# A change to a kernel

A Trainium2 kernel in raw Bass. Each change is traced through the code before it is run; then its result is given, and at the end why.

## The kernel

This version passes the check below. Parts that the changes do not touch are left out, as marked.

~~~python
import numpy as np
from concourse import mybir
from concourse.alu_op_type import AluOpType as ALU
F32 = mybir.dt.float32
BF16 = mybir.dt.bfloat16
F16 = mybir.dt.float16
ACT = mybir.ActivationFunctionType
P = 128
B, DIM, IMG = 8, 256, 64
DINNER, DSTATE, HEADS = 512, 64, 8
HD = DINNER // HEADS
HH = HEADS // 2
HALF = DINNER // 2
# ... lines 14 to 20 stand in the diff
CH = TOK // P
GPB = IMG // ROWS
# ... lines 23 to 29 stand in the diff
NPR = 4
# ... lines 31 to 50 stand in the diff
    def __init__(self, j, i):
        self.j, self.i = j, i
# ... lines 53 to 57 left out
    def known(self):
# ... lines 59 to 87 left out
def build(nc, x, w_in, ln_w, ln_b, conv_w, conv_b, conv_bc, a_log, d_skip, dt_bias, rms_w, w_out, out):
    from contextlib import ExitStack
    with ExitStack() as ctx:
        def sb(name, shape, dt=F32):
            return ctx.enter_context(nc.sbuf_tensor(name, [P, *shape], dt))
        sem = {k: ctx.enter_context(nc.semaphore(k)) for k in PER}
        dma = {k: [ctx.enter_context(nc.semaphore(f"{k}{r}")) for r in range(2)]
               for k in ("x_loaded", "xr_loaded", "out_stored", "hi_placed", "mid_placed", "lo_placed")}
# ... lines 96 to 107 stand in the diff
        u_ps = bank("u_ps", 2)
        a_ps, m_ps, d_ps, t_ps, y_ps, s_ps = (bank(n) for n in ("a_ps", "m_ps", "d_ps", "t_ps", "y_ps", "s_ps"))
        w_sb = sb("w_sb", [2, KT, DPROJ], F16)
        wo_sb = sb("wo_sb", [2, XT, DIM], F16)
        lnw_sb, lnb_sb = sb("lnw_sb", [KT]), sb("lnb_sb", [KT])
        cw_sb, cb_sb = sb("cw_sb", [UT, NT]), sb("cb_sb", [UT])
# ... lines 114 to 124 stand in the diff
        acc = sb("acc", [UT, RING, IMG])
        pr = sb("pr", [NPR, ROWS, IMG])
        xs = sb("xs", [2, XT, TOK])
        bt, ct = sb("bt", [2, TOK]), sb("ct", [2, 2, TOK])
        z = sb("z", [2, CH, DINNER])
        room = z[:].rearrange("p s c d -> p (s c d)")
# ... lines 131 to 147 stand in the diff
            return dec[:, n.j % 4, lo:lo + w]
        gm_btok = sb("gm_btok", [2, P + DSTATE])
        gm, btok = gm_btok[:, :, 0:P], gm_btok[:, :, P:P + DSTATE]
        xdt, xd, dx = sb("xdt", [2, DINNER]), sb("xd", [2, DINNER]), sb("dx", [2, DINNER])
        yb = sb("yb", [CH, DINNER])
        junk = sb("junk", [DINNER], BF16)
        rms = sb("rms", [2, 3])
        ynt = sb("ynt", [2, 2, XT, TOK], F16)
        st, sd = sb("st", [2, HALF]), sb("sd", [HALF])
        block = ctx.enter_context(nc.Block())
        def count(name, n, k=None):
            per = PER[name]
            k = per - 1 if k is None else k
            if n.known is not None:
                return max(n.known * per + k + 1, 0)
            assert n.j * per + k >= 0, (name, n.j, k)
            return n.i * (GPB * per) + (n.j * per + k + 1)
        def chunk(n, c):
            return (n + c // CH, c % CH)
        def at_a(t, c):
            return chunk(t - 2, c - 1)
        def at_b(t, c):
            return chunk(t - 2, c - 2)
        def at_c(t, c):
            return chunk(t - 2, c - 3)
        def landed(n):
            if n.known is not None and n.known < 0:
                return 0
# ... lines 176 to 183 stand in the diff
            return ap.rearrange("p (h d) -> p h d", h=h)
        def per_head(ap, w=HD, h=HEADS):
            return ap.unsqueeze(2).to_broadcast([P, h, w])
        def u_bank(t, m):
            return (3 * t.j + m) % 2
        A_USES = (("z", -2, 1, "z_ready", 1), ("z", -2, 3, "z_ready", 3), ("u", 0, 3, "tap_made", NT - 1),
                  ("u", 0, 4, "tap_made", 2 * NT - 1))
        M_USES = (("z", -2, 0, "z_ready", 0), ("z", -2, 2, "z_ready", 2), ("dt", 0, 0, "dt_biased", 0),
# ... lines 192 to 204 left out
        def _(sp):
# ... lines 206 to 217 left out
            def step(t):
                load(t + 3)
                n = t - 2
                if n.exists:
                    sp.wait_ge(dma["out_stored"][(n - 2).j % 2], landed(n - 2))
                    sp.dma_start(xr[:, n.j % 2], image(x, n)).then_inc(dma["xr_loaded"][n.j % 2], 16)
                n = t - 1
                if n.exists:
                    for name, ready, a in (("hi_placed", "acs_hi", 0), ("mid_placed", "acs_mid", 1),
# ... lines 227 to 235 stand in the diff
                    sp.dma_start(image(out, n), xr[:, n.j % 2]).then_inc(dma["out_stored"][n.j % 2], 16)
            steps(sp, step)
            for stored in dma["out_stored"]:
                sp.wait_ge(stored, GROUPS // 2 * 16)
        @block.tensor
# ... lines 241 to 257 stand in the diff
                    pe.wait_ge(dma["x_loaded"][n.j % 2], landed(n))
                    bank_free(pe, M_USES, t, "mean")
                    for k in range(KT):
                        last = pe.matmul(m_ps[:, 0, :], mean_w[:], xb[:, n.j % 2, k, :], start=k == 0, stop=k == KT - 1)
                    last.then_inc(sem["mean_done"], 1)
# ... lines 263 to 265 left out
                    pe.wait_ge(sem["squared"], count("squared", n))
# ... lines 267 to 270 left out
            def project_u(t, m):
                if t.exists:
                    if m == 0:
                        pe.wait_ge(sem["xn_ready"], count("xn_ready", t))
                    if m in VT:
                        before, q = (t, m - 2) if m >= 2 else (t - 1, m + 1)
                        pe.wait_ge(sem["conv_step"], count("conv_step", before, NT * q + NT - 1))
                        dst = u_ps[:, u_bank(t, m), :]
                    else:
                        bank_free(pe, A_USES, t, "u", m)
# ... lines 281 to 290 stand in the diff
                    dst = a_ps if c % 2 else m_ps
# ... lines 292 to 301 stand in the diff
                    for c in range(CH):
                        for i, (a, b) in enumerate(SPLIT):
                            for k in range(KT):
                                last = pe.matmul(m_ps[:, 0, c * HEADS:(c + 1) * HEADS],
                                                 xn[:, t.j % 4, b, k, c * P:(c + 1) * P],
                                                 w_sb[:, a, k, DPROJ - HEADS:],
                                                 start=i + k == 0, stop=i == len(SPLIT) - 1 and k == KT - 1)
                    last.then_inc(sem["dt_done"], 1)
# ... lines 310 to 312 left out
                    pe.wait_ge(sem["da_ready"], count("da_ready", n))
# ... lines 314 to 323 left out
            def project_out(t, m):
                n = t - 3
                if n.exists:
# ... lines 327 to 329 left out
                    for i, (a, b) in enumerate(SPLIT):
                        for k in range(XT):
                            last = pe.matmul(m_ps[:, 0, :], wo_sb[:, a, k, m * P:(m + 1) * P], ynt[:, n.j % 2, b, k, :],
                                             start=i + k == 0, stop=i == len(SPLIT) - 1 and k == XT - 1)
                    last.then_inc(sem["o_done"], 1)
            def exponents(t, c, j):
                n, k = at_a(t, c)
                if not n.exists:
                    return
                tok = slice(k * P, (k + 1) * P)
                if k == 0 and j == 0:
                    for name in ("hi_placed", "mid_placed", "lo_placed"):
# ... lines 342 to 353 stand in the diff
                    return
                tok = slice(k * P, (k + 1) * P)
                if k == 0:
                    pe.wait_ge(sem["conv_ready"], count("conv_ready", n))
                if n.known == 0 and k == 1:
                    pe.wait_ge(sem["gb_ready"], count("gb_ready", n, k - 1))
                pe.wait_ge(sem["s_ready"], count("s_ready", n, k - 2))
                pe.matmul(s_ps[:, 0, 0:P], bt[:, n.j % 2, tok], ct[:, 0, n.j % 2, tok], start=True, stop=True)
                pe.transpose(s_ps[:, 0, P:2 * P], bt[:, n.j % 2, tok], ident[:]).then_inc(sem["gb_done"], 1)
# ... lines 363 to 367 left out
                    pe.wait_ge(sem["conv_ready"], count("conv_ready", n, XT - 1))
# ... lines 369 to 379 left out
                pe.wait_ge(sem["s_ready"], count("s_ready", n, k - 1))
# ... lines 381 to 390 left out
                pe.wait_ge(sem["m_ready"], count("m_ready", n, 2 * k + 1))
# ... lines 392 to 400 left out
                pe.wait_ge(sem["xd_ready"], count("xd_ready", n, k))
                m, q = at_a(t, c)
                if m.exists:
                    pe.wait_ge(sem["gb_ready"], count("gb_ready", m, q))
                pe.wait_ge(sem["s_ready"], count("s_ready", n, k - 1))
# ... lines 406 to 408 left out
                last.then_inc(sem["state_done"], 1)
# ... lines 410 to 413 left out
                pe.wait_ge(sem["yn_ready"], count("yn_ready", n, k))
# ... lines 415 to 459 left out
        @block.scalar
        def _(act):
# ... lines 462 to 468 stand in the diff
                    act.wait_ge(sem["centered"], count("centered", n))
                    act.wait_ge(sem["var_done"], count("var_done", n - 1))
                    act.activation(sq[:], xc[:], ACT.Square).then_inc(sem["squared"], 1)
            def rstd_of(t):
                n = t + 2
# ... lines 474 to 481 stand in the diff
                n = t + 1
# ... lines 483 to 488 stand in the diff
                if n.exists:
                    act.wait_ge(sem["dt_biased"], count("dt_biased", n))
                    v, a = dtv[:, n.j % 4], dta[:, n.j % 4]
                    act.activation(a, v, ACT.Abs).then_inc(sem["dt_abs"], 1)
                    act.activation(v, v, ACT.Relu).then_inc(sem["dt_pos"], 1)
                    act.wait_ge(sem["dt_abs"], count("dt_abs", n))
                    act.activation(a, a, ACT.Exp, scale=-1.0).then_inc(sem["dt_exp"], 1)
                    act.wait_ge(sem["dt_exp"], count("dt_exp", n))
                    act.activation(a, a, ACT.Ln, bias=1.0).then_inc(sem["dt_log"], 1)
            def decays(t):
                n = t - 1
                if n.exists:
                    act.wait_ge(sem["decay_done"], count("decay_done", n))
                    act.activation(dec[:, n.j % 4], m_ps[:, 0, 0:64 + CH * HH],
                                   ACT.Exp).then_inc(sem["dec_ready"], 1)
                    for placed in dma["hi_placed"]:
                        act.wait_ge(placed, placed_all(n - 1))
                    act.wait_ge(sem["d_done"], count("d_done", n - 2))
                    act.activation(pieces[0:CH * HEADS, 0, :], m_ps[0:CH * HEADS, 0, P:2 * P], ACT.Copy).then_inc(
                        sem["acs_hi"], 1)
            def split_mid(t):
                n = t - 1
                if n.exists:
                    act.wait_ge(sem["acs_rest"], count("acs_rest", n))
                    for placed in dma["mid_placed"]:
# ... lines 514 to 526 stand in the diff
                    act.wait_ge(sem["d_done"], count("d_done", n, 2 * k + j))
                    act.activation(d_ps[:, 0, :], d_ps[:, 0, :], ACT.Exp).then_inc(sem["e_ready"], 1)
            def rms_of(t, c):
                n, k = at_c(t, c)
                if n.exists:
                    act.wait_ge(sem["y_gated"], count("y_gated", n, k))
                    act.wait_ge(sem["yn_ready"], count("yn_ready", n, k - 2))
                    act.wait_ge(sem["ss_ready"], count("ss_ready", n, k - 1))
                    act.activation(junk[:], yb[:, k, :], ACT.Square,
                                   accum_out=rms[:, k % 2, 0:1]).then_inc(sem["ss_ready"], 1)
                    act.wait_ge(sem["ss_ready"], count("ss_ready", n, k))
                    act.activation(rms[:, k % 2, 1:2], rms[:, k % 2, 0:1], ACT.Ln,
                                   bias=EPS / YSCALE ** 2, scale=1.0 / (DINNER * YSCALE ** 2)).then_inc(sem["rms_log"], 1)
# ... lines 540 to 545 stand in the diff
                    act.wait_ge(sem["yt_done"], count("yt_done", n, k))
                    if k == 0:
                        act.wait_ge(sem["o_done"], count("o_done", n - 2))
                    act.activation(ynt[:, n.j % 2, 0, :, k * P:(k + 1) * P],
                                   t_ps[:, 0, :].rearrange("p (j q) -> p j q", j=XT),
                                   ACT.Copy).then_inc(sem["yt_hi"], 1)
# ... lines 552 to 554 left out
                    act.wait_ge(sem["z_done"], count("z_done", n, c))
                    act.wait_ge(sem["y_gated"], count("y_gated", n - 2, c))
                    act.activation(z[:, n.j % 2, c, :], (a_ps if c % 2 else m_ps)[:, 0, :], ACT.Silu,
                                   scale=unscale[:, 0:1]).then_inc(sem["z_ready"], 1)
# ... lines 559 to 564 left out
                        act.wait_ge(sem["conv_step"], count("conv_step", after_conv(n), NT * m + NT - 1))
# ... lines 566 to 569 left out
                                   ACT.Silu, bias=cb_sb[:, m:m + 1]).then_inc(sem["conv_ready"], 1)
# ... lines 571 to 580 left out
                                       ACT.Silu, bias=bias).then_inc(sem["conv_ready"], 1)
            def to_exp(t):
                act.preload_act_table_set("natural_log_exp_and_others")
            def taps(t, lo, hi):
# ... lines 585 to 587 left out
                for q in range(lo, hi):
# ... lines 589 to 595 left out
                        act.wait_ge(sem["u_done"], count("u_done", t, U_ORDER.index(m)))
                        for r, nr, o in segments(g, dy):
                            last = act.activation(acc[:, m, o:o + nr, :], src[:, r:r + nr, :], ACT.Copy, scale=w)
                    else:
                        add = (NT - 1) * a + i - 1
                        act.wait_ge(sem["tap_added"], count("tap_added", t, add - NPR))
                        if i == 1 and g == 0:
                            act.activation(acc[:, m, 0, :], src[:, 0, :], ACT.Copy, scale=w)
                        r = segments(g, dy)[0][0]
                        nr = sum(s[1] for s in segments(g, dy))
                        last = act.activation(pr[:, add % NPR, r:r + nr, u0:u1], src[:, r:r + nr, u0:u1],
                                              ACT.Copy, scale=w)
                    last.then_inc(sem["tap_made"], 1)
# ... lines 609 to 617 stand in the diff
                        silu_bc(t)
                        turned(t, c)
                        for k in range(CH):
# ... lines 621 to 640 left out
                        taps(t, 16, 18)
            steps(act, step)
# ... lines 643 to 712 stand in the diff
                if n.exists:
                    dve.wait_ge(sem["mean_done"], count("mean_done", n))
                    dve.wait_ge(sem["xn_ready"], count("xn_ready", n - 1))
                    dve.tensor_tensor(xc[:], xb[:, n.j % 2],
                                      m_ps[:, 0, :].unsqueeze(1).to_broadcast([P, KT, TOK]),
                                      ALU.subtract).then_inc(sem["centered"], 1)
            def dt_bias_add(t):
                n = t
                if n.exists:
# ... lines 722 to 728 stand in the diff
                if n.exists:
                    dve.wait_ge(sem["xt_done"], count("xt_done", n, k))
                    dve.wait_ge(sem["xd_ready"], count("xd_ready", n, k - 2))
                    dve.wait_ge(sem["ydiag_done"], count("ydiag_done", n, k - 2))
                    dve.tensor_tensor(heads(xdt[:, k % 2, :]), heads(t_ps[:, 0, :]),
                                      per_head(dt[:, n.j % 4, k, :]), ALU.mult).then_inc(sem["xdt_ready"], 1)
            def x_skip(t, c):
                n, k = at_a(t, c)
                if n.exists:
# ... lines 738 to 743 stand in the diff
                    dve.wait_ge(sem["e_ready"], count("e_ready", n, 2 * k + j))
# ... lines 745 to 753 stand in the diff
                    dve.wait_ge(sem["yoff_done"], count("yoff_done", n, k))
                    dve.wait_ge(sem["yt_done"], count("yt_done", n, k - 4))
                    dve.tensor_tensor(heads(yb[:, k, :]), heads(y_ps[:, 0, :]),
                                      per_head(decay(n, 0, k)), ALU.mult).then_inc(sem["yoff_scaled"], 1)
# ... lines 758 to 761 left out
                    dve.wait_ge(sem["yd_added"], count("yd_added", n, k))
# ... lines 763 to 767 left out
                    dve.wait_ge(sem["acs_hi"], count("acs_hi", n))
                    dve.wait_ge(sem["acs_lo"], count("acs_lo", n - 1))
                    dve.tensor_tensor(rest[0:CH * HEADS, :], m_ps[0:CH * HEADS, 0, P:2 * P],
                                      pieces[0:CH * HEADS, 0, :], ALU.subtract).then_inc(sem["acs_rest"], 1)
# ... lines 772 to 774 left out
                    dve.wait_ge(sem["state_done"], count("state_done", n, k))
                    dve.wait_ge(sem["s_decayed"], count("s_decayed", n, k))
                    dve.tensor_tensor(st[:, k % 2, :], sd[:], s_ps[:, 0, 0:HALF], ALU.add).then_inc(sem["s_ready"], 1)
# ... lines 778 to 780 left out
                    dve.wait_ge(sem["yt_hi"], count("yt_hi", n, k))
# ... lines 782 to 791 left out
                                             ALU.mult, ALU.add).then_inc(sem["out_ready"], 1)
            def convolve(t, lo, hi):
# ... lines 794 to 796 left out
                for q in range(lo, hi):
# ... lines 798 to 802 left out
                    if i == 0:
                        dve.wait_ge(sem["u_done"], count("u_done", t, U_ORDER.index(m)))
                        dve.wait_ge(sem["conv_ready"], count("conv_ready", t - 3, m))
                        for r, nr, o in segments(g, dy):
                            last = dve.tensor_scalar(acc[:, m, o:o + nr, :], src[:, r:r + nr, :], w, None, ALU.mult)
                    else:
                        dve.wait_ge(sem["conv_step"], count("conv_step", t, q - 1))
                        for r, nr, o in segments(g, dy):
                            if i == 1 and g == 0:
                                dve.tensor_scalar(acc[:, m, 0, :], src[:, 0, :], w, None, ALU.mult)
                                r, nr, o = r + 1, nr - 1, o + 1
                            dst = acc[:, m, o:o + nr, o0:o1]
                            last = dve.scalar_tensor_tensor(dst, src[:, r:r + nr, u0:u1], w, dst, ALU.mult, ALU.add)
                    last.then_inc(sem["conv_step"], 1)
# ... lines 817 to 822 stand in the diff
                    x_skip(t, c)
                    convolve(t, *((0, 0), (7, 8), (14, 15), (21, 22))[c])
# ... lines 825 to 844 left out
        def _(pool):
# ... lines 846 to 852 stand in the diff
            pool.wait_ge(const_ready, 5)
            pool.affine_select(out=ident[:], in_=ident[:], compare_op=ALU.is_equal, fill=0.0, base=0,
                               pattern=[[-1, P]], channel_multiplier=1).then_inc(const_ready, 1)
            pool.affine_select(out=tri[:], in_=tri[:], compare_op=ALU.is_ge, fill=0.0, base=0,
                               pattern=[[1, P]], channel_multiplier=-1).then_inc(const_ready, 1)
            pool.affine_select(out=after[:], in_=after[:], compare_op=ALU.is_gt, fill=0.0, base=0,
                               pattern=[[-1, P]], channel_multiplier=1).then_inc(const_ready, 1)
# ... lines 860 to 893 stand in the diff
                n = t + 1
                if n.exists:
                    pool.wait_ge(sem["rstd_ready"], count("rstd_ready", n))
                    product(xc[:], xc[:], rstd[:].unsqueeze(1).to_broadcast([P, KT, TOK]), "xc_scaled")
            def xn_lower(t):
                n = t + 1
                if n.exists:
                    pool.wait_ge(sem["xn_hi"], count("xn_hi", n))
# ... lines 902 to 905 left out
                    pool.wait_ge(sem["dt_log"], count("dt_log", n))
                    product(dt[:, n.j % 4], dtv[:, n.j % 4], dta[:, n.j % 4], "dt_ready", ALU.add)
                    pool.wait_ge(sem["dt_ready"], count("dt_ready", n))
# ... lines 909 to 914 left out
                    pool.wait_ge(sem["acs_mid"], count("acs_mid", n))
# ... lines 916 to 928 left out
                    pool.wait_ge(sem["state_done"], count("state_done", n, k - 2))
                    product(heads(xd[:, k % 2, :]), heads(xdt[:, k % 2, :]), per_head(decay(n, 1, k)),
                            "xd_ready")
            def decayed_state(t, c):
                n, k = at_b(t, c)
                if n.exists:
                    pool.wait_ge(sem["s_ready"], count("s_ready", n, k - 1))
                    start = n.j % GPB == 0 and k == 0
                    s = zeros[:, 0:HALF] if start else st[:, (k - 1) % 2, :]
                    product(heads(sd[:], h=HH), heads(s, h=HH), per_head(decay(n, 2, k), h=HH), "s_decayed")
            def gate(t, c):
                n, k = at_b(t, c)
                if n.exists:
# ... lines 942 to 952 stand in the diff
                g = t.j % GPB
                for q in range(lo, hi):
                    a, i = divmod(q, NT - 1)
# ... lines 956 to 961 left out
                    for r, nr, o in segments(g, dy):
                        if i == 1 and g == 0:
                            r, nr, o = r + 1, nr - 1, o + 1
                        dst = acc[:, m, o:o + nr, o0:o1]
                        last = pool.tensor_tensor(dst, dst, pr[:, q % NPR, r:r + nr, u0:u1], ALU.add)
                    last.then_inc(sem["tap_added"], 1)
            def step(t):
                for c in range(CH):
                    decayed_state(t, c)
# ... lines 971 to 977 stand in the diff
                        xn_lower(t)
# ... lines 979 to 1013 left out
~~~

## The check

Each version is built for the chip and then run in the instruction-level simulator with its race detector on. The run must end, and the outputs must be finite and agree with the reference within bounds. A version can fail by a data race, a semaphore race, a deadlock, NaN or inf, wrong values, a read of memory that it has not written, or a refusal by the build. The simulator fills memory that was never written with NaN and refuses most reads of bytes that still belong to an earlier tile.

## Change 1, to the kernel above

~~~diff
--- before.py
+++ after.py
@@ -14,7 +14,6 @@
 KT = DIM // P
 UT = (DINNER + 2 * DSTATE) // P
 XT = DINNER // P
-NBIAS = DINNER + UT * P
 DPROJ = 2 * DINNER + 2 * DSTATE + HEADS
 ROWS = 8
 TOK = ROWS * IMG
@@ -23,7 +22,7 @@
 GROUPS = B * GPB
 RING = 32
 EPS = 1e-5
-CONSTS = 30
+CONSTS = 16
 VT = (0, 1, 2)
 AT = (3, 4)
 PIECES = 3
@@ -31,20 +30,18 @@
 TAPS = ((0, 1), (1, 1), (1, 0), (1, 2), (2, 1), (2, 0), (2, 2), (0, 0), (0, 2))
 NT = len(TAPS)
 U_ORDER = (0, 1, 3, 2, 4)
-XSCALE, YSCALE = 64.0, 32.0
-WMAX = 1024.0
+XMAX, WMAX, YSCALE = 1024.0, 1024.0, 32.0
 TINY = 1e-30
 SPLIT = ((0, 0), (0, 1), (1, 0))
-NEVER = -2.0 ** 100
 PER = dict(
     mean_done=1, var_done=1, u_done=UT, z_done=CH, dt_done=1, decay_done=1, xt_done=CH, gb_done=CH, d_done=2 * CH,
     ydiag_done=CH, yoff_done=CH, state_done=CH, yt_done=CH, o_done=2,
     centered=1, dt_biased=1, xdt_ready=CH, dx_ready=CH, yoff_scaled=CH, m_ready=2 * CH, y_summed=CH, ynt_ready=CH,
-    s_ready=CH, out_ready=2, conv_step=NT * len(VT), acs_rest=1,
-    squared=1, lnvar=1, rstd_ready=1, xn_hi=1, dt_abs=1, dt_pos=1, dt_exp=1, dt_log=1, dec_ready=1, acs_hi=1, acs_mid=1,
-    e_ready=2 * CH, gb_ready=CH, ss_ready=CH, rms_log=CH, rms_ready=CH, yt_hi=CH, z_ready=CH, conv_ready=UT + 2,
+    s_ready=CH, gb_ready=CH, out_ready=2, conv_step=NT * len(VT), acs_rest=1,
+    squared=1, lnvar=1, rstd_ready=1, xn_whole=1, xn_hi=1, dt_abs=1, dt_pos=1, dt_exp=1, dt_log=1, dec_ready=1, acs_hi=1, acs_mid=1,
+    e_ready=2 * CH, ss_ready=CH, yn_ready=CH, rms_log=CH, rms_ready=CH, yt_hi=CH, z_ready=CH, conv_ready=UT + 2,
     tap_made=NT * len(AT),
-    xc_scaled=1, xn_ready=1, dt_ready=1, da_ready=1, yd_added=CH, xd_ready=CH, s_decayed=CH, y_gated=CH, yn_ready=CH,
+    xc_scaled=1, xn_ready=1, dt_ready=1, da_ready=1, yd_added=CH, xd_ready=CH, s_decayed=CH, y_gated=CH,
     tap_added=(NT - 1) * len(AT), acs_lo=1,
 )
 class At:
@@ -96,12 +93,11 @@
         w_loaded = ctx.enter_context(nc.semaphore("w_loaded"))
         const_ready = ctx.enter_context(nc.semaphore("const_ready"))
         w_scaled = ctx.enter_context(nc.semaphore("w_scaled"))
-        bias_done = ctx.enter_context(nc.semaphore("bias_done"))
         w_peak = ctx.enter_context(nc.semaphore("w_peak"))
         w_peak_moved = ctx.enter_context(nc.semaphore("w_peak_moved"))
         w_step = ctx.enter_context(nc.semaphore("w_step"))
-        bias_ready = ctx.enter_context(nc.semaphore("bias_ready"))
-        bias_step = ctx.enter_context(nc.semaphore("bias_step"))
+        ln_step = ctx.enter_context(nc.semaphore("ln_step"))
+        sums_step = ctx.enter_context(nc.semaphore("sums_step"))
         a_exp = ctx.enter_context(nc.semaphore("a_exp"))
         def bank(name, n=1):
             return ctx.enter_context(nc.psum_tensor(name, [P, n, 512], F32))
@@ -114,11 +110,9 @@
         cbc_sb = sb("cbc_sb", [1])
         rms_sb = sb("rms_sb", [XT])
         alog_sb, a_sb, dsk_sb, dtb_sb = (sb(n, [HEADS]) for n in ("alog_sb", "a_sb", "dsk_sb", "dtb_sb"))
-        dtbias = sb("dtbias", [HEADS])
         mean_w, ones, ident, tri, after = (sb(n, [P]) for n in ("mean_w", "ones", "ident", "tri", "after"))
+        causal = sb("causal", [P + DSTATE])
         zeros = sb("zeros", [512])
-        ones_bf = sb("ones_bf", [512], BF16)
-        bias_rows = sb("bias_rows", [NBIAS], BF16)
         xb, xr = sb("xb", [2, KT, TOK]), sb("xr", [2, KT, TOK])
         xc, sq, rstd = sb("xc", [KT, TOK]), sb("sq", [KT, TOK]), sb("rstd", [TOK])
         xn = sb("xn", [4, 2, KT, TOK], F16)
@@ -131,17 +125,16 @@
         after_w, after_wo = KT * DPROJ, KT * DPROJ + XT * DIM
         w_raw = room[:, 0:after_w].rearrange("p (k d) -> p k d", k=KT)
         wo_raw = room[:, after_w:after_wo].rearrange("p (k d) -> p k d", k=XT)
-        lnb_bc = room[:, after_wo:after_wo + KT * P].rearrange("p (k q) -> p k q", k=KT)
-        bias_left = xs[:].rearrange("p s c d -> p (s c d)")[:, 0:NBIAS]
-        bias_piece = sb("bias_piece", [NBIAS], BF16)
-        peak, peaks = sb("peak", [3, 2]), sb("peaks", [3])
-        wscale, scale, unscale = sb("wscale", [2, 2]), sb("scale", [2]), sb("unscale", [2])
+        picks = sb("picks", [2 + HH])
+        peak, peaks = sb("peak", [3, 3]), sb("peaks", [4])
+        ln_abs, ln_s = sb("ln_abs", [2, KT]), sb("ln_s", [2, KT])
+        wscale, scale, unscale = sb("wscale", [2, 3]), sb("scale", [2]), sb("unscale", [2])
         dtv, dta, dt = (sb(n, [4, CH, HEADS]) for n in ("dtv", "dta", "dt"))
         da = sb("da", [2, P])
         dec = sb("dec", [4, 2 * CH * HEADS + CH * HH])
         rest, pieces = sb("rest", [P]), sb("pieces", [PIECES, P], BF16)
-        sums = sb("sums", [2, 2, TOK], BF16)
-        of_head_s, of_head_q = sb("of_head_s", [HEADS, P], BF16), sb("of_head_q", [HEADS, P], BF16)
+        sum_s = sb("sum_s", [2, 2, TOK], BF16)
+        sum_q = sb("sum_q", [2, CH, HH, P], BF16)
         em = sb("em", [2, HEADS, P])
         def decay(n, kind, k):
             lo, w = (2 * CH * HEADS + k * HH, HH) if kind == 2 else ((kind * CH + k) * HEADS, HEADS)
@@ -176,8 +169,8 @@
             return n.i * (GPB // 2 * 16) + 16 * (n.j // 2 + 1)
         def placed_all(n):
             if n.known is not None:
-                return max(n.known + 1, 0) * CH * 16
-            return n.i * (GPB * CH * 16) + (n.j + 1) * CH * 16
+                return max(n.known + 1, 0) * 2 * CH * 16
+            return n.i * (GPB * 2 * CH * 16) + (n.j + 1) * 2 * CH * 16
         def after_conv(n):
             return n + 1 if (n + 1).exists else n
         def heads(ap, w=HD, h=HEADS):
@@ -227,9 +220,14 @@
                                            ("lo_placed", "acs_lo", 2)):
                         sp.wait_ge(sem[ready], count(ready, n))
                         for c in range(CH):
-                            for side in range(2):
-                                sp.dma_start(sums[a * HEADS:(a + 1) * HEADS, side, n.j % 2, c * P:(c + 1) * P],
-                                             pieces[c * HEADS:(c + 1) * HEADS, a, :]).then_inc(dma[name][side], 16)
+                            for i in range(2):
+                                to, of = a * HEADS + i * HH, c * HEADS + i * HH
+                                sp.dma_start(sum_s[to:to + HH, i, n.j % 2, c * P:(c + 1) * P],
+                                             pieces[of:of + HH, a, :]).then_inc(dma[name][0], 16)
+                        for h in range(HEADS):
+                            to = (PIECES + a) * HEADS + h
+                            sp.dma_start(sum_q[to:to + 1, n.j % 2, :, h % HH, :],
+                                         pieces[h:CH * HEADS:HEADS, a, :]).then_inc(dma[name][1], 16)
                 n = t - 3
                 if n.exists:
                     sp.wait_ge(sem["out_ready"], count("out_ready", n))
@@ -241,17 +239,11 @@
         def _(pe):
             pe.wait_ge(const_ready, CONSTS)
             pe.wait_ge(w_loaded, 16 * 11)
-            pe.wait_ge(w_scaled, 1)
-            for lo, w, dst in ((0, DINNER, y_ps[:, 0, :]), (DINNER, 512, t_ps[:, 0, :]),
-                               (DINNER + 512, P + HEADS, s_ps[:, 0, 0:P + HEADS])):
-                for k in range(KT):
-                    last = pe.matmul(dst, lnb_bc[:, k, :], w_raw[:, k, lo:lo + w], start=k == 0, stop=k == KT - 1)
-            last.then_inc(bias_done, 1)
-            pe.wait_ge(w_peak, 5)
-            pe.transpose(m_ps[0:2, 0, 0:P], peak[:, 2, :], ident[:]).then_inc(w_peak_moved, 1)
-            pe.wait_ge(w_peak, 7)
-            pe.matmul(m_ps[:, 0, 0:2], ones[0:2, :], peaks[0:2, 1:3], start=True, stop=True).then_inc(w_peak_moved, 1)
-            pe.wait_ge(w_scaled, 4)
+            pe.wait_ge(w_peak, 6)
+            pe.transpose(m_ps[0:3, 0, 0:P], peak[:, 2, :], ident[:]).then_inc(w_peak_moved, 1)
+            pe.wait_ge(w_peak, 8)
+            pe.matmul(m_ps[:, 0, 0:3], ones[0:3, :], peaks[0:3, 1:4], start=True, stop=True).then_inc(w_peak_moved, 1)
+            pe.wait_ge(w_scaled, 2)
             def mean(t):
                 n = t + 2
                 if n.exists:
@@ -281,10 +273,10 @@
                         dst = a_ps[:, 0, :]
                     for i, (a, b) in enumerate(SPLIT):
                         for k in range(KT):
-                            pe.matmul(dst, w_sb[:, a, k, DINNER + m * P:DINNER + (m + 1) * P], xn[:, t.j % 4, b, k, :],
-                                      start=i + k == 0, stop=False)
-                    pe.matmul(dst, bias_rows[:, DINNER + m * P:DINNER + (m + 1) * P], ones_bf[:],
-                              start=False, stop=True).then_inc(sem["u_done"], 1)
+                            last = pe.matmul(dst, w_sb[:, a, k, DINNER + m * P:DINNER + (m + 1) * P],
+                                             xn[:, t.j % 4, b, k, :],
+                                             start=i + k == 0, stop=i == len(SPLIT) - 1 and k == KT - 1)
+                    last.then_inc(sem["u_done"], 1)
             def project_z(t, c):
                 n = t - 2
                 if n.exists:
@@ -292,10 +284,10 @@
                     bank_free(pe, A_USES if c % 2 else M_USES, t, "z", c)
                     for i, (a, b) in enumerate(SPLIT):
                         for k in range(KT):
-                            pe.matmul(dst[:, 0, :], xn[:, n.j % 4, b, k, c * P:(c + 1) * P], w_sb[:, a, k, 0:DINNER],
-                                      start=i + k == 0, stop=False)
-                    pe.matmul(dst[:, 0, :], ones_bf[:, 0:P], bias_rows[:, 0:DINNER],
-                              start=False, stop=True).then_inc(sem["z_done"], 1)
+                            last = pe.matmul(dst[:, 0, :], xn[:, n.j % 4, b, k, c * P:(c + 1) * P],
+                                             w_sb[:, a, k, 0:DINNER],
+                                             start=i + k == 0, stop=i == len(SPLIT) - 1 and k == KT - 1)
+                    last.then_inc(sem["z_done"], 1)
             def project_dt(t):
                 if t.exists:
                     bank_free(pe, M_USES, t, "dt")
@@ -342,12 +334,9 @@
                         for placed in dma[name]:
                             pe.wait_ge(placed, placed_all(n))
                 pe.wait_ge(sem["m_ready"], count("m_ready", n, 2 * k + j - 1))
-                pe.matmul(d_ps[:, 0, :], sums[:, 0, n.j % 2, tok],
-                          of_head_s[:, 4 * j:4 * j + 4, :].rearrange("p h q -> p (h q)"), start=True, stop=False)
-                for h in range(4):
-                    last = pe.matmul(d_ps[:, 0, h * P:(h + 1) * P], of_head_q[:, 4 * j + h, :],
-                                     sums[:, 1, n.j % 2, tok], start=False, stop=h == 3)
-                last.then_inc(sem["d_done"], 1)
+                pe.matmul(d_ps[:, 0, :], sum_s[:, j, n.j % 2, tok],
+                          sum_q[:, n.j % 2, k].rearrange("p h q -> p (h q)"),
+                          start=True, stop=True).then_inc(sem["d_done"], 1)
             def g_and_b(t, c):
                 n, k = at_a(t, c)
                 if not n.exists:
@@ -462,7 +451,7 @@
             act.wait_ge(w_loaded, 16 * 11)
             act.activation(a_sb[:], alog_sb[:], ACT.Exp).then_inc(a_exp, 1)
             act.wait_ge(const_ready, CONSTS)
-            act.wait_ge(w_scaled, 4)
+            act.wait_ge(w_scaled, 2)
             def square(t):
                 n = t + 2
                 if n.exists:
@@ -474,8 +463,7 @@
                 if n.exists:
                     act.wait_ge(sem["var_done"], count("var_done", n))
                     act.wait_ge(sem["xc_scaled"], count("xc_scaled", n - 1))
-                    act.activation(rstd[:], m_ps[:, 0, :], ACT.Ln,
-                                   bias=EPS / XSCALE ** 2, scale=1.0 / XSCALE ** 2).then_inc(sem["lnvar"], 1)
+                    act.activation(rstd[:], m_ps[:, 0, :], ACT.Ln, bias=EPS).then_inc(sem["lnvar"], 1)
                     act.wait_ge(sem["lnvar"], count("lnvar", n))
                     act.activation(rstd[:], rstd[:], ACT.Exp, scale=-0.5).then_inc(sem["rstd_ready"], 1)
             def xn_upper(t):
@@ -483,6 +471,11 @@
                 if n.exists:
                     act.wait_ge(sem["xc_scaled"], count("xc_scaled", n))
                     act.wait_ge(sem["z_done"], count("z_done", n - 4))
+                    for k in range(KT):
+                        last = act.activation(xc[:, k, :], xc[:, k, :], ACT.Identity, bias=ln_s[:, 1, k:k + 1],
+                                              scale=ln_s[:, 0, k:k + 1])
+                    last.then_inc(sem["xn_whole"], 1)
+                    act.wait_ge(sem["xn_whole"], count("xn_whole", n))
                     act.activation(xn[:, n.j % 4, 0], xc[:], ACT.Copy).then_inc(sem["xn_hi"], 1)
             def softplus(t):
                 n = t
@@ -514,13 +507,6 @@
                         act.wait_ge(placed, placed_all(n - 1))
                     act.activation(pieces[0:CH * HEADS, 1, :], rest[0:CH * HEADS, :], ACT.Copy).then_inc(
                         sem["acs_mid"], 1)
-            def small(t, c):
-                n, k = at_a(t, c)
-                if n.exists:
-                    act.wait_ge(sem["gb_done"], count("gb_done", n, k))
-                    act.wait_ge(sem["m_ready"], count("m_ready", n, 2 * (k - 2) + 1))
-                    act.wait_ge(sem["state_done"], count("state_done", n, k - 2))
-                    act.activation(gm_btok[:, k % 2, :], s_ps[:, 0, 0:P + DSTATE], ACT.Copy).then_inc(sem["gb_ready"], 1)
             def exps(t, c, j):
                 n, k = at_a(t, c)
                 if n.exists:
@@ -540,6 +526,12 @@
                     act.wait_ge(sem["rms_log"], count("rms_log", n, k))
                     act.activation(rms[:, k % 2, 2:3], rms[:, k % 2, 1:2], ACT.Exp, scale=-0.5).then_inc(
                         sem["rms_ready"], 1)
+            def normalise(t, c):
+                n, k = at_c(t, c)
+                if n.exists:
+                    act.wait_ge(sem["rms_ready"], count("rms_ready", n, k))
+                    act.activation(yb[:, k, :], yb[:, k, :], ACT.Copy, scale=rms[:, k % 2, 2:3]).then_inc(
+                        sem["yn_ready"], 1)
             def turned(t, c):
                 n, k = at_c(t, c)
                 if n.exists:
@@ -609,9 +601,9 @@
             def step(t):
                 for c in range(CH):
                     exps(t, c, 0)
-                    small(t, c)
                     rms_of(t, c)
                     exps(t, c, 1)
+                    normalise(t, c)
                     if c == 0:
                         for m in range(XT):
                             silu_x(t, m)
@@ -643,70 +635,69 @@
         @block.vector
         def _(dve):
             dve.wait_ge(w_loaded, 16 * 11)
-            for k in range(KT):
-                i = dve.tensor_copy(lnb_bc[:, k, :], lnb_sb[:, k:k + 1].to_broadcast([P, P]))
-            i.then_inc(w_scaled, 1)
-            dve.wait_ge(bias_done, 1)
-            for k in range(KT):
-                i = dve.tensor_scalar(w_raw[:, k, :], w_raw[:, k, :], lnw_sb[:, k:k + 1], None, ALU.mult)
-            i.then_inc(w_scaled, 1)
             for k in range(XT):
                 i = dve.tensor_scalar(wo_raw[:, k, :], wo_raw[:, k, :], rms_sb[:, k:k + 1], None, ALU.mult)
             i.then_inc(w_scaled, 1)
-            dve.tensor_copy(bias_left[:, 0:DINNER], y_ps[:, 0, :]).then_inc(bias_ready, 1)
-            dve.tensor_copy(bias_left[:, DINNER:DINNER + 512], t_ps[:, 0, :]).then_inc(bias_ready, 1)
-            dve.tensor_copy(bias_left[:, DINNER + 512:NBIAS], s_ps[:, 0, 0:P]).then_inc(bias_ready, 1)
-            dve.tensor_tensor(dtbias[:], dtb_sb[:], s_ps[:, 0, P:P + HEADS], ALU.add).then_inc(bias_ready, 1)
-            dve.wait_ge(w_scaled, 3)
+            for a, src in enumerate((lnw_sb, lnb_sb)):
+                i = dve.scalar_tensor_tensor(ln_abs[:, a, :], src[:], -1.0, src[:], ALU.mult, ALU.max)
+            i.then_inc(ln_step, 1)
+            dve.wait_ge(ln_step, 1)
+            dve.scalar_tensor_tensor(ln_abs[:, 0, :], ln_abs[:, 0, :], float(DIM) ** 0.5, ln_abs[:, 1, :],
+                                     ALU.mult, ALU.add).then_inc(ln_step, 1)
+            dve.wait_ge(ln_step, 2)
+            dve.tensor_reduce(peak[:, 2, 2:3], ln_abs[:, 0, :], mybir.AxisListType.X, ALU.max).then_inc(w_peak, 1)
+            dve.wait_ge(w_scaled, 1)
             for p, (lo, hi) in enumerate(((0, after_w), (after_w, after_wo))):
                 for a, op in enumerate((ALU.max, ALU.min)):
                     dve.tensor_reduce(peak[:, a, p:p + 1], room[:, lo:hi], mybir.AxisListType.X, op).then_inc(
                         w_peak, 1)
-            dve.wait_ge(w_peak, 4)
-            dve.scalar_tensor_tensor(peak[:, 2, :], peak[:, 1, :], -1.0, peak[:, 0, :], ALU.mult, ALU.max).then_inc(
-                w_peak, 1)
+            dve.wait_ge(w_peak, 5)
+            dve.scalar_tensor_tensor(peak[:, 2, 0:2], peak[:, 1, 0:2], -1.0, peak[:, 0, 0:2], ALU.mult,
+                                     ALU.max).then_inc(w_peak, 1)
             dve.wait_ge(w_peak_moved, 1)
-            dve.tensor_reduce(peaks[0:2, 0:1], m_ps[0:2, 0, 0:P], mybir.AxisListType.X, ALU.max).then_inc(w_peak, 1)
+            dve.tensor_reduce(peaks[0:3, 0:1], m_ps[0:3, 0, 0:P], mybir.AxisListType.X, ALU.max).then_inc(w_peak, 1)
             dve.wait_ge(const_ready, CONSTS)
-            dve.wait_ge(w_peak, 6)
-            dve.tensor_scalar(peaks[0:2, 1:3], ident[0:2, 0:2], peaks[0:2, 0:1], None, ALU.mult).then_inc(w_peak, 1)
+            dve.wait_ge(w_peak, 7)
+            dve.tensor_scalar(peaks[0:3, 1:4], ident[0:3, 0:3], peaks[0:3, 0:1], None, ALU.mult).then_inc(w_peak, 1)
+            taken = PIECES * HEADS
+            of_half = ident[:, taken:2 * taken].rearrange("p (a i h) -> p i a h", a=PIECES, i=2)
+            for i in range(2):
+                dve.tensor_reduce(picks[:, i:i + 1], of_half[:, i], mybir.AxisListType.XY, ALU.add).then_inc(sums_step, 1)
+            of_slot = ident[:, 0:taken].rearrange("p (a h) -> p h a", h=HH)
+            for h in range(HH):
+                dve.tensor_reduce(picks[:, 2 + h:3 + h], of_slot[:, h], mybir.AxisListType.X, ALU.add).then_inc(sums_step, 1)
+            dve.wait_ge(sums_step, 2 + HH)
+            for i in range(2):
+                dve.tensor_scalar(sum_s[:, i].rearrange("p k (c q) -> p (k c) q", q=P),
+                                  ones[:].unsqueeze(1).to_broadcast([P, 2 * CH, P]), picks[:, i:i + 1], None,
+                                  ALU.mult).then_inc(sums_step, 1)
+            for h in range(HH):
+                dve.tensor_scalar(sum_q[:, :, :, h, :].rearrange("p k c q -> p (k c) q"),
+                                  ones[:].unsqueeze(1).to_broadcast([P, 2 * CH, P]), picks[:, 2 + h:3 + h], -1.0,
+                                  ALU.mult, ALU.mult).then_inc(sums_step, 1)
             dve.wait_ge(w_peak_moved, 2)
-            dve.tensor_scalar(wscale[:, 0], m_ps[:, 0, 0:2], 1.0 / WMAX, TINY, ALU.mult, ALU.max).then_inc(w_step, 1)
+            dve.tensor_scalar(wscale[:, 0], m_ps[:, 0, 0:3], 1.0 / WMAX, TINY, ALU.mult, ALU.max).then_inc(w_step, 1)
             dve.wait_ge(w_step, 1)
             dve.reciprocal(wscale[:, 1], wscale[:, 0]).then_inc(w_step, 1)
             dve.wait_ge(w_step, 2)
-            for p, by in enumerate((XSCALE, YSCALE)):
-                i = dve.tensor_scalar(scale[:, p:p + 1], wscale[:, 1, p:p + 1], by, None, ALU.mult)
+            dve.tensor_tensor(unscale[:, 0:1], wscale[:, 0, 0:1], wscale[:, 0, 2:3], ALU.mult)
+            dve.tensor_scalar(unscale[:, 1:2], wscale[:, 0, 1:2], 1.0 / YSCALE, None, ALU.mult)
+            for a, src in enumerate((lnw_sb, lnb_sb)):
+                i = dve.tensor_scalar(ln_s[:, a, :], src[:], wscale[:, 1, 2:3], None, ALU.mult)
             i.then_inc(w_step, 1)
             dve.wait_ge(w_step, 3)
-            dve.reciprocal(unscale[:], scale[:]).then_inc(w_step, 1)
-            dve.wait_ge(w_step, 4)
             for p, (raw, dst) in enumerate(((w_raw, w_sb), (wo_raw, wo_sb))):
                 dve.tensor_scalar(raw, raw, wscale[:, 1, p:p + 1], None, ALU.mult).then_inc(w_step, 1)
+                dve.wait_ge(w_step, 4 + 3 * p)
+                dve.tensor_copy(dst[:, 0], raw).then_inc(w_step, 1)
                 dve.wait_ge(w_step, 5 + 3 * p)
-                dve.tensor_copy(dst[:, 0], raw).then_inc(w_step, 1)
-                dve.wait_ge(w_step, 6 + 3 * p)
                 dve.tensor_tensor(dst[:, 1], raw, dst[:, 0], ALU.subtract).then_inc(w_step, 1)
-            dve.wait_ge(bias_ready, 4)
-            dve.tensor_scalar(bias_left, bias_left, scale[:, 0:1], None, ALU.mult).then_inc(bias_step, 1)
-            for a in range(PIECES):
-                dve.wait_ge(bias_step, 3 * a + 1)
-                dve.tensor_copy(bias_piece[:], bias_left).then_inc(bias_step, 1)
-                dve.wait_ge(bias_step, 3 * a + 2)
-                dve.tensor_tensor(bias_left, bias_left, bias_piece[:], ALU.subtract).then_inc(bias_step, 1)
-                if a == 0:
-                    i = dve.tensor_scalar(bias_rows[:], bias_piece[:], ident[:, a:a + 1], None, ALU.mult)
-                else:
-                    i = dve.scalar_tensor_tensor(bias_rows[:], bias_piece[:], ident[:, a:a + 1], bias_rows[:],
-                                                 ALU.mult, ALU.add)
-                i.then_inc(bias_step, 1)
-            dve.wait_ge(bias_step, 3 * PIECES + 1)
             dve.tensor_scalar(cw_sb[:].rearrange("p m a -> p (m a)"), cw_sb[:].rearrange("p m a -> p (m a)"),
                               unscale[:, 0:1], None, ALU.mult).then_inc(w_step, 1)
+            dve.wait_ge(a_exp, 1)
+            dve.tensor_scalar(a_sb[:], a_sb[:], -1.0, None, ALU.mult).then_inc(w_step, 1)
             dve.wait_ge(w_step, 11)
-            dve.wait_ge(a_exp, 1)
-            dve.tensor_scalar(a_sb[:], a_sb[:], -1.0, None, ALU.mult).then_inc(bias_ready, 1)
-            dve.wait_ge(bias_ready, 5)
+            dve.wait_ge(sums_step, 2 * (2 + HH))
             dve.nop().then_inc(w_scaled, 1)
             def center(t):
                 n = t + 2
@@ -722,7 +713,7 @@
                     dve.wait_ge(sem["dt_done"], count("dt_done", n))
                     dve.scalar_tensor_tensor(dtv[:, n.j % 4], m_ps[:, 0, 0:32].rearrange("p (c h) -> p c h", c=CH),
                                              unscale[:, 0:1],
-                                             dtbias[:].unsqueeze(1).to_broadcast([P, CH, HEADS]),
+                                             dtb_sb[:].unsqueeze(1).to_broadcast([P, CH, HEADS]),
                                              ALU.mult, ALU.add).then_inc(sem["dt_biased"], 1)
             def x_tokens(t, c):
                 n, k = at_a(t, c)
@@ -738,6 +729,13 @@
                     dve.wait_ge(sem["yd_added"], count("yd_added", n, k - 2))
                     dve.tensor_tensor(heads(dx[:, k % 2, :]), heads(t_ps[:, 0, :]), per_head(dsk_sb[:]),
                                       ALU.mult).then_inc(sem["dx_ready"], 1)
+            def small(t, c):
+                n, k = at_a(t, c)
+                if n.exists:
+                    dve.wait_ge(sem["gb_done"], count("gb_done", n, k))
+                    dve.wait_ge(sem["state_done"], count("state_done", n, k - 2))
+                    dve.tensor_tensor(gm_btok[:, k % 2, :], s_ps[:, 0, 0:P + DSTATE], causal[:],
+                                      ALU.mult).then_inc(sem["gb_ready"], 1)
             def masked(t, c, j):
                 n, k = at_a(t, c)
                 if n.exists:
@@ -745,9 +743,9 @@
                     if j == 0:
                         dve.wait_ge(sem["gb_ready"], count("gb_ready", n, k))
                         dve.wait_ge(sem["ydiag_done"], count("ydiag_done", n, k - 2))
-                    dve.tensor_tensor(em[:, k % 2, 4 * j:4 * j + 4, :], heads(d_ps[:, 0, :], h=4),
-                                      gm[:, k % 2, :].unsqueeze(1).to_broadcast([P, 4, P]),
-                                      ALU.mult).then_inc(sem["m_ready"], 1)
+                    dve.scalar_tensor_tensor(em[:, k % 2, 4 * j:4 * j + 4, :], heads(d_ps[:, 0, :], h=4), 1.0,
+                                             gm[:, k % 2, :].unsqueeze(1).to_broadcast([P, 4, P]),
+                                             ALU.min, ALU.mult).then_inc(sem["m_ready"], 1)
             def off_scale(t, c):
                 n, k = at_b(t, c)
                 if n.exists:
@@ -817,6 +815,7 @@
             def step(t):
                 for c in range(CH):
                     convolve(t, *((0, 0), (6, 7), (13, 14), (20, 21))[c])
+                    small(t, c)
                     masked(t, c, 0)
                     off_scale(t, c)
                     x_tokens(t, c)
@@ -846,7 +845,7 @@
             pool.memset(mean_w[:], 1.0 / DIM).then_inc(const_ready, 1)
             pool.memset(ones[:], 1.0).then_inc(const_ready, 1)
             pool.memset(zeros[:], 0.0).then_inc(const_ready, 1)
-            pool.memset(ones_bf[:], 1.0).then_inc(const_ready, 1)
+            pool.memset(causal[:], 1.0).then_inc(const_ready, 1)
             for c in (ident, tri, after):
                 last = pool.memset(c[:], 1.0)
             last.then_inc(const_ready, 1)
@@ -860,34 +859,16 @@
             pool.memset(yb[:], 0.0).then_inc(const_ready, 1)
             pool.wait_ge(const_ready, 9)
             pool.memset(junk[:], 0.0).then_inc(const_ready, 1)
-            pool.memset(sums[:, 0], 1.0).then_inc(const_ready, 1)
-            pool.memset(sums[:, 1], NEVER).then_inc(const_ready, 1)
-            pool.memset(of_head_s[:], NEVER).then_inc(const_ready, 1)
-            pool.memset(of_head_q[:], 0.0).then_inc(const_ready, 1)
             pool.memset(bt[:], 0.0).then_inc(const_ready, 1)
             pool.memset(ct[:], 0.0).then_inc(const_ready, 1)
             pool.memset(da[:], 0.0).then_inc(const_ready, 1)
             pool.memset(st[:], 0.0).then_inc(const_ready, 1)
             pool.memset(sd[:], 0.0).then_inc(const_ready, 1)
-            pool.wait_ge(const_ready, 19)
-            def select(tile, compare_op, fill, base, pattern):
-                pool.affine_select(out=tile, in_=tile, compare_op=compare_op, fill=fill, base=base,
-                                   pattern=pattern, channel_multiplier=1).then_inc(const_ready, 1)
-            taken = PIECES * HEADS
-            by_token, by_head = [[0, 2 * CH], [-1, P]], [[0, HEADS], [-1, P]]
-            select(sums[:, 0].rearrange("p k (c q) -> p (k c) q", q=P), ALU.is_equal, 0.0, 0, by_token)
-            select(sums[:, 1].rearrange("p k (c q) -> p (k c) q", q=P), ALU.is_gt, 0.0, -taken, by_token)
-            select(of_head_s[:], ALU.is_gt, 0.0, 0, by_head)
-            select(of_head_q[:], ALU.not_equal, 1.0, -taken, by_head)
-            pool.wait_ge(const_ready, 23)
-            select(of_head_s[:], ALU.is_ge, 0.0, -taken, [[0, HEADS], [0, P]])
-            for a in range(PIECES):
-                pool.wait_ge(const_ready, 24 + 2 * a)
-                select(of_head_s[:], ALU.not_equal, -1.0, -HEADS * a, [[-1, HEADS], [0, P]])
-                select(of_head_q[:], ALU.not_equal, 1.0, -HEADS * a, [[-1, HEADS], [0, P]])
+            pool.affine_select(out=causal[:, 0:P], in_=causal[:, 0:P], compare_op=ALU.is_ge, fill=0.0, base=0,
+                               pattern=[[1, P]], channel_multiplier=-1).then_inc(const_ready, 1)
             pool.wait_ge(const_ready, CONSTS)
             pool.wait_ge(w_loaded, 16 * 11)
-            pool.wait_ge(w_scaled, 4)
+            pool.wait_ge(w_scaled, 2)
             def product(out_, a, b, name, op=ALU.mult):
                 pool.tensor_tensor(out_, a, b, op).then_inc(sem[name], 1)
             def norm(t):
@@ -942,11 +923,6 @@
                     pool.wait_ge(sem["y_summed"], count("y_summed", n, k))
                     pool.wait_ge(sem["z_ready"], count("z_ready", n, k))
                     product(yb[:, k, :], yb[:, k, :], z[:, n.j % 2, k, :], "y_gated")
-            def normalise(t, c):
-                n, k = at_c(t, c)
-                if n.exists:
-                    pool.wait_ge(sem["rms_ready"], count("rms_ready", n, k))
-                    product(yb[:, k, :], yb[:, k, :], rms[:, k % 2, 2:3].to_broadcast([P, DINNER]), "yn_ready")
             def add_taps(t, lo, hi):
                 if not t.exists:
                     return
@@ -971,7 +947,6 @@
                     if c == 0:
                         add_taps(t - 1, 15, 16)
                         norm(t)
-                    normalise(t, c)
                     skip(t, c)
                     decayed_x(t, c)
                     if c == 1:
~~~

### Trace

1. The hunks in order.
   - Constants: `CONSTS = 16`, `NEVER` and `NBIAS` gone. `PER` gains `xn_whole`; `gb_ready` and `yn_ready` stay `CH`.
   - Buffers: bias tiles removed; `causal`, `picks`, `ln_abs`, `ln_s`, `sum_s`, `sum_q` added; `peak`, `peaks`, `wscale` widened.
   - `placed_all` doubled and SP's placement DMAs rewritten.
   - PE: bias matmuls dropped, peak transpose on 3 rows, one `d_ps` matmul.
   - ACT: layer-norm affine and `normalise` added, `small` removed.
   - DVE: new preamble, `small` added, `masked` takes a minimum.
   - Pool: new constants, `normalise` removed.

2. Does `CONSTS` match? `mean_w`, `ones`, `zeros`, `causal` give 4 and the triple memset 5. Three selects give 8, and the tail `yb` reaches the printed wait for 9. `junk`, `bt`, `ct`, `da`, `st`, `sd` make 15, and the `causal` select 16. The memset of `causal` was counted before the wait for 5. The select keeps 1 where free index ≥ partition, and columns 128 to 191 stay 1.

3. `w_scaled`: 1 after the `wo_raw` scaling and 2 at the final `nop`; PE, ACT and Pool wait for 2. `w_step`: 1, 2, 3, then 4–6 for `p = 0` and 7–9 for `p = 1`, with waits `4 + 3 * p` and `5 + 3 * p` meeting 4, 5, 7, 8. `cw_sb` gives 10, `a_sb` 11, and the wait is 11. These counts close.

4. `w_peak`: the `ln_abs` reduce gives 1, four `room` reduces 5, the combine 6 (PE waits 6), `peaks[0:3, 0:1]` 7, the diagonal 8 (PE waits 8). `peak[:, 2, 0:3]` is fully written before the transpose. The matmul of `ones[0:3, :]` with a 3×3 diagonal puts each peak on every partition. It overwrites `m_ps` only after the reduce that read it was counted.

5. Is the scaling still right? `ln_abs` bounds |xn| by 16·|w| + |b|. `ln_s` multiplies weight and bias by 1024/peak, and `unscale[:, 0]` is the product of the weight and xn scales. `w_raw` no longer carries `lnw_sb`, because `xn_upper` applies it. The projected bias now comes through xn, so `dtb_sb` alone is right in `dt_bias_add`. Ln loses its 1/64² together with its matching EPS. `unscale[:, 1]` is the output-weight peak scale over 32, as before.

6. `xn_upper` rewrites `xc` in place after `xc_scaled(n)`. The two Identity calls are counted by `xn_whole`, which is waited before the Copy reads `xc`; Pool's `xn_lower` waits `xn_hi`. `center` for the next group waits `xn_ready(n - 1)`. No unordered access to `xc` shows.

7. `picks`: columns 24–47 split `(a i h)` give 1 on rows 24 + 8a + 4i + h; columns 0–23 split with `h = 4` give 1 on rows below 24 with row mod 4 = h. `sums_step` reaches 6 before the picks are read, and 2 + 4 more make 12, the final wait. `sum_s[:, i]` merges strides 512 and 128 and `sum_q[..., h, :]` merges 2048 and 512; both merges are exact. Every partition of both parities is written before the `nop` lets ACT, and so `acs_hi` and the DMAs, begin.

8. The matmul algebra: for half j, rows 8a + 4j + h carry acs of the partition token against −1 in slot h. Rows 24 + 8a + 4j + h carry 1 against acs of the free token in that slot only. Rows of the other half are zero in `sum_s[:, j]`. The result is acs(free) − acs(partition), with target on the free axis, which agrees with `causal`.

9. Placement counts: `[0]` gets 4·2 DMAs of 16 = 128 per group; `[1]` gets 8 heads of 16 = 128. `placed_all` adds 2·4·16 = 128. For `n.j = 0` in iteration i it gives i·GPB·128 + 128. Waits take the whole total, which the Trainium skill's DMA page requires for landed data. Overwriting parity `n.j % 2` follows `act.wait_ge(sem["d_done"], count("d_done", n - 2))`, before `acs_hi`.

10. Are the new DMA patterns legal? `pieces[h:CH * HEADS:HEADS, a, :]` steps 8 partitions in dim 0 with 4 rows of 128. The destination is `[1, 4, 128]` on one partition, its later step staying within that row. Element counts are equal at 512, ranks differ. The Trainium skill states no rank rule, so whether the builder balances these shapes remains a residual risk.

11. `small` on DVE reads `s_ps` after `gb_done(n, k)` and writes slot `k % 2`. The dropped `m_ready` wait guarded against `masked` of chunk k − 2, which now precedes on the same engine; the intervening `masked` of k − 1 waits on `e_ready` behind PE. The `btok` reader is covered by the retained `state_done(n, k - 2)`. `masked` waits `gb_ready` before reading `gm`. One PSUM input per instruction is kept.

12. Can the exponent overflow? Above the diagonal acs(free) − acs(partition) is positive, and Exp in fp32 may reach inf, since the `NEVER` rows are gone. `ALU.min` with 1.0 comes before the multiply by `gm`, so inf becomes 1, and 1·0 = 0; no NaN follows. On and below the causal side the exponent is ≤ 0 up to rounding, so the clamp does not alter the result. An intermediate inf in `d_ps` depends on input sizes not printed.

13. `normalise` on ACT waits `rms_ready`, and ACT had already waited `y_gated` and `ss_ready` for that chunk. PE waits `yn_ready` before the transpose. It now follows `exps(t, c, 1)`: a cycle would need PE to put the chunk's transpose before `exponents(t, c, 1)`, and PE's step order is left out. DVE's `small` waits on `g_and_b`, whose product `masked` already needed.

14. Space: removed 1024 + 2304 + 2304 + 32 + 4096 + 4096 = 13856 bytes per partition. Added 768 + 4096 + 8192 and under 200 of small tiles. The total falls.

15. Weighing: no certain fault appears. The riskiest new access is the in-place Exp result read by `masked`, closed by `ALU.min, ALU.mult`; `placed_all` closes the new DMA tiles. Residual risks are an inf seen on the way, the rank mismatch of the `sum_q` DMA, and the unseen PE order. The forecast is a pass.

Verdict before the run: it passes the check (chance of passing: 70 in 100).

### Result

The version produced NaN or inf.

~~~text
NonfiniteError: dt.float32@d_ps_set:[[512, 128], [1, 512]]_acted has 12474 nonfinite elements, 19.0338134765625%
~~~

## Trying a fix

Step 12 names this fault: Exp reaches inf above the diagonal before `ALU.min` acts. The message counts 12474 nonfinite elements, 19.03% of the 128 by 512 `d_ps` result, at the activation. The exponent itself has to be capped at zero before Exp.

~~~diff
--- before.py
+++ after.py
@@ -41,5 +41,5 @@
     squared=1, lnvar=1, rstd_ready=1, xn_whole=1, xn_hi=1, dt_abs=1, dt_pos=1, dt_exp=1, dt_log=1, dec_ready=1, acs_hi=1, acs_mid=1,
     e_ready=2 * CH, ss_ready=CH, yn_ready=CH, rms_log=CH, rms_ready=CH, yt_hi=CH, z_ready=CH, conv_ready=UT + 2,
-    tap_made=NT * len(AT),
+    tap_made=NT * len(AT), d_capped=2 * CH,
     xc_scaled=1, xn_ready=1, dt_ready=1, da_ready=1, yd_added=CH, xd_ready=CH, s_decayed=CH, y_gated=CH,
     tap_added=(NT - 1) * len(AT), acs_lo=1,
@@ -512,5 +512,7 @@
                 if n.exists:
                     act.wait_ge(sem["d_done"], count("d_done", n, 2 * k + j))
-                    act.activation(d_ps[:, 0, :], d_ps[:, 0, :], ACT.Exp).then_inc(sem["e_ready"], 1)
+                    act.activation(d_ps[:, 0, :], d_ps[:, 0, :], ACT.Relu, scale=-1.0).then_inc(sem["d_capped"], 1)
+                    act.wait_ge(sem["d_capped"], count("d_capped", n, 2 * k + j))
+                    act.activation(d_ps[:, 0, :], d_ps[:, 0, :], ACT.Exp, scale=-1.0).then_inc(sem["e_ready"], 1)
             def rms_of(t, c):
                 n, k = at_c(t, c)
~~~

Relu of the negated exponent followed by Exp of its negation gives exp(min(x, 0)), so no element overflows and causal values stay. `d_capped` rises once per half-chunk, like `e_ready`, and orders the in-place pair. No tile is added, only one semaphore. The remaining risk is a later fault that the first stop hid, such as the new placements or the moved `small` and `normalise`; a pass is more likely than not. Chance of passing: 80 in 100.

The patched version passed the check.

The run confirms that capping the exponent before Exp removes the nonfinite values; the patched version was not run on a chip. This cures the fault and keeps the change, at the price of one more ACT pass and wait per half-chunk. `ALU.min` with 1.0 is now redundant. The cause says "above the diagonal"; with partitions as rows, the positive exponents lie below it, where the free token comes first. No other printed place needs the mend.

## Why change 1 failed

The check lists "NaN or inf" as a failure of its own, and the run showed that it covers an intermediate: a nonfinite activation result on the way fails, even if a later instruction would remove it. Before the change, the `NEVER` rows made those exponents hugely negative inside the matmul, so Exp gave 0 there.

On a chip, the code would clamp inf to 1 and `causal` zero it, so probably only the checker objects; this was not run.

The trace in hindsight. Step 12 reached the place and let it go. It closed on "no NaN follows" and set aside the intermediate as dependent on "input sizes not printed". It assumed that only a value reaching an output counts, though the check does not limit "NaN or inf" to the outputs. With partitions as rows and the free axis as columns, its "Above the diagonal" also names the wrong side.

The printed code showed the order: `exps` stores into `d_ps`, and only afterwards does `masked` apply `ALU.min`. A clamp at 1.0 in place of the `NEVER` rows was itself evidence that large exponents were expected.

Step 15 repeated the error by naming `ALU.min, ALU.mult` as what closes the riskiest access, and it left the inf as a residual risk.

The counts in steps 2, 3, 4, 7, 9 and 14 hold on recounting. The rank doubt in step 10 did not materialise: the build produced a program, and the patched version passed with those DMAs untouched.

To carry over. When a change moves a mask from before an exponential to a clamp after it, work out the exponent on the masked side and ask whether the stored intermediate can overflow. A later minimum does not satisfy a check that rejects a nonfinite intermediate.
